# A change to a kernel

A Trainium2 kernel in raw Bass. Each change is traced through the code before it is run; then its result is given, and at the end why.

## The inputs

From the reference program:

~~~python
kernel_name = 'mk_hybrid_d1_jaxref_r8_f1d7cb'
~~~

The reference program's inputs, by name, type and shape:

~~~text
L0_attn_a_hidden_states: float32 [1, 2048, 256]
L0_attn_a_Wq: float32 [256, 384]
L0_attn_a_Wk: float32 [256, 384]
L0_attn_a_Wv: float32 [256, 384]
L0_attn_a_Wa: float32 [256, 6]
L0_attn_a_Wb: float32 [256, 6]
L0_attn_a_Wg: float32 [256, 384]
L0_attn_a_Wo: float32 [384, 256]
L0_attn_a_conv_q: float32 [384, 4]
L0_attn_a_conv_k: float32 [384, 4]
L0_attn_a_conv_v: float32 [384, 4]
L0_attn_a_rms_w: float32 [64]
L0_attn_b_Wq: float32 [256, 256]
L0_attn_b_Wkv: float32 [256, 64]
L0_attn_b_Wk: float32 [64, 256]
L0_attn_b_Wv: float32 [64, 256]
L0_attn_b_Wo: float32 [256, 256]
L0_ffn_gate_up_proj: float32 [8, 352, 256]
L0_ffn_down_proj: float32 [8, 256, 176]
L0_ffn_router_w: float32 [8, 256]
~~~

## The kernel

This version passes the check below. Parts that the changes do not touch are left out, as marked.

~~~python
from contextlib import ExitStack
import numpy as np
import concourse.bass as bass
from concourse import mybir
P = 128
F32 = mybir.dt.float32
F32R = mybir.dt.float32r
BF16 = mybir.dt.bfloat16
I32 = mybir.dt.int32
U32 = mybir.dt.uint32
ALU = mybir.AluOpType
ACT = mybir.ActivationFunctionType
AX = mybir.AxisListType
T, D = 2048, 256
KD = D // P
# ... lines 16 to 18 left out
PAD = 4
# ... lines 20 to 25 left out
SLOT_TILES = 23
HB, HD = 16, 16
LAT = 64
PERSIST = 16
WIN = PERSIST + 2 * P
HG = HB // 2
STK = 3 * HD
# ... lines 33 to 37 left out
def before(it, k=1, n=1):
    return it * n + k
def build(nc, t, out):
    ctx = ExitStack()
    with ctx:
        def sb(name, shape, dt=F32):
            return ctx.enter_context(nc.sbuf_tensor(name, shape, dt))
        def sem(name):
            return ctx.enter_context(nc.semaphore(name))
# ... lines 47 to 51 left out
        xTh = sb("xTh", [P, KD, PAD + T], F32R)
        xTl = sb("xTl", [P, KD, PAD + T], F32R)
# ... lines 54 to 60 left out
        bank = [ctx.enter_context(nc.psum_tensor(f"bank{i}", [P, 2, CH], F32)) for i in range(4)]
# ... lines 62 to 101 left out
        def tail_split_dve(dve, tl, it):
            dve.wait_ge(tl.xh_ready, now(it + tl.turn0))
            dve.tensor_tensor(xTl[:, :, bass.ds(it * CH + tl.base, CH)], psY[:],
                              xTh[:, :, bass.ds(it * CH + tl.base, CH)].bitcast(F32),
# ... lines 106 to 118 left out
        def tail_act(act, tl, it):
            act.wait_ge(tl.xT_ready, now(it + tl.turn0))
            act.activation(xTh[:, :, bass.ds(it * CH + tl.base, CH)], psY[:], ACT.Copy).then_inc(tl.xh_ready, 1)
# ... lines 122 to 128 left out
        with nc.Block() as block:
            @block.sync
            def _(sp):
                sp.dma_start(ident[:], t["ident"]).then_inc(consts_in, 16)
                for c in range(NCH):
                    tiles = slice(c * TPC, (c + 1) * TPC)
# ... lines 135 to 147 left out
            def _(dve):
# ... lines 149 to 152 left out
                for w in (xTh, xTl):
# ... lines 154 to 179 left out
        QS = stack_ctx.enter_context(nc.sbuf_tensor("b_QS", [P, HB // 2, 6 * P], F32R, side="right"))
        down = down_ctx.enter_context(nc.sbuf_tensor("f1_wd", [FK, 2, NE * 2 * FH], F32, side="right"))
        tl = Tail("N")
        recurrence(nc, ctx, rec_ctx, rec_wts, x, xn, xTh, xTl, yT, psY, bank, tl, credit, tail_stats_dve, tail_xn_dve, tail_split_dve,
# ... lines 184 to 189 left out
        common = (x, xn, xTh, xTl, stats, meanvar, vareps, rstd, minus_half, bank, sem)
        with ExitStack() as at_ctx:
            at = AttentionConstants(nc, at_ctx, t, QS, sem)
            experts(nc, m, down, back, *common, ffn_sems, ident, last=False, at=at)
# ... lines 194 to 196 left out
            attention(nc, at, m, down, back, *common, ident)
# ... lines 198 to 200 left out
def recurrence_weights(nc, ctx, far, prep, t, sem):
    def sb(name, shape, dt=F32):
        return ctx.enter_context(nc.sbuf_tensor(name, shape, dt))
    def fb(name, shape, dt=F32):
        return far.enter_context(nc.sbuf_tensor(name, shape, dt, side="right"))
# ... lines 206 to 217 left out
    def pb(name, shape, dt=F32):
        return prep.enter_context(nc.sbuf_tensor(name, shape, dt))
# ... lines 220 to 241 left out
    def load(sp):
        for dst, src in loads:
            sp.dma_start(dst, src).then_inc(a_in, 16)
# ... lines 245 to 282 left out
def recurrence(nc, octx, ctx, wts, x, xn, xTh, xTl, yT, psY, bank, tl, credit, tail_stats_dve, tail_xn_dve, tail_split_dve,
               tail_pool, tail_pe, tail_act, osem, ident, minus_half, m, down):
    wfh, wfl, wvh, wvl, wgh, wgl, woh, wol, wabh, wabl, sel, selr, headsum, convv, rmsw, sscale, (w, o, gate, sq) = wts
    with ctx:
        def sb(name, shape, dt=F32):
            return ctx.enter_context(nc.sbuf_tensor(name, shape, dt))
# ... lines 289 to 338 left out
        with nc.Block() as block:
            @block.tensor
            def _(pe):
                credit(pe, (vg_ready, NVG), (f_ready, 1), (ab_ready, 1), (beta_ready, 1), (alpha_ready, 1),
                       (ss_ready, 1), (rT_ready, 1), (rb_ready, 1), (tl.y_ready, 1), (tl.xT_ready, 1))
                def angles(it, u):
# ... lines 345 to 347 left out
                    for j in range(TAPS):
                        for k in range(KD):
                            cols = bass.ds(it * CH + PAD - TAPS + 1 + j, CH)
                            for wt, xx in ((wfh, xTh), (wfl, xTh), (wfh, xTl)):
# ... lines 352 to 356 left out
                def project(it, dst, wh, wl, c0, c1):
                    n = 0
                    for k in range(KD):
                        cols = bass.ds(it * CH + PAD, CH)
                        for wt, xx in ((wh, xTh), (wl, xTh), (wh, xTl)):
                            last = pe.matmul(dst, wt[:, k, c0:c1], xx[:, k, cols],
# ... lines 363 to 394 left out
                def squares(it):
                    for g in range(GT):
                        pe.wait_ge(sq_ready, now(it, g + 1, GT))
                        for i in range(TPC):
                            last = pe.matmul(psB[:, 0, i * HA:(i + 1) * HA], sq[:, g, i * P:(i + 1) * P],
                                             headsum[:, g // 2, 0:HA], start=g == 0 and i == 0, stop=g == GT - 1,
                                             skip_group_check=True)
# ... lines 402 to 435 left out
                for it in range(NCH):
# ... lines 437 to 452 left out
                    if it == ROUTED_AT:
                        pe.wait_ge(tl.xl_ready, now(it - 1))
                        pe_logits(pe, m, xTh, xTl, 0, psY[:, 0])
# ... lines 456 to 462 left out
                    if it == ROUTED_AT:
                        pe_ranks(pe, m, 0, 0, psB[:, 0])
# ... lines 465 to 521 left out
            def _(pool):
                credit(pool, (tl.rstd_ready, 1), (tl.vareps_ready, 1), (rms_ready, 1))
                pairs = [(i, c) for i in range(NTH) for c in range(2)]
# ... lines 525 to 662 left out
class Routed:
    def __init__(self, nc, octx, t, sem):
        def sb(name, shape, dt=F32):
            return octx.enter_context(nc.sbuf_tensor("f_" + name, shape, dt))
# ... lines 667 to 696 left out
        self.lg_ready, self.pre_ready = sem("f_lg"), sem("f_pre")
        self.route, self.ex_done = sem("f_route"), sem("f_ex")
        self.sent = [sem("f_sent0"), sem("f_sent1")]
        self.y_out = [sem(f"f_y_out{i}") for i in range(YB)]
# ... lines 701 to 704 left out
    def load(self, sp, t):
        sp.dma_start(self.r_raw[:], t["wr"].rearrange("(k p) m -> p k m", p=P)).then_inc(self.small_in, 16)
        sp.dma_start(self.t_raw[:], t["tri"]).then_inc(self.small_in, 16)
        sp.dma_start(self.lower[:], t["lower"].broadcast_to([P, NE * NE])).then_inc(self.small_in, 16)
        sp.dma_start(self.tile_index[:], t["tile"]).then_inc(self.small_in, 16)
        for k in range(KD):
            sp.dma_start(self.gu[:, k], t["wgu"][k * P:(k + 1) * P]).then_inc(self.w_in, 16)
        sp.wait_ge(self.prep, 1)
        for h in range(2):
            sp.dma_start(self.xs[h].rearrange("(t p) d -> p t d", p=P),
                         self.zero[:].unsqueeze(1).broadcast_to([P, SLOT_TILES, D])).then_inc(self.filled, 16)
    def load_down(self, sp, down):
        for k in range(2):
            sp.dma_start(down[:, k], self.wd_in_dram[k * FK:(k + 1) * FK]).then_inc(self.d_in, 16)
    def clear(self, dve):
        dve.memset(self.zero[:], 0.0).then_inc(self.prep, 1)
        dve.memset(self.ones[:], 1.0).then_inc(self.prep, 1)
        dve.memset(self.ones8[:], 1.0).then_inc(self.prep, 1)
    def prepare(self, dve):
        dve.wait_ge(self.small_in, 64)
        dve.tensor_copy(self.wr[:, :, 0], self.r_raw[:]).then_inc(self.prep, 1)
# ... lines 726 to 733 stand in the diff
NG = 2 * SLOT_TILES
TAKEN, RANKED, COPIED, EXPERTS_KNOWN, SLOTS_KNOWN, DIFF_KNOWN, SHARED = 2, 10, 12, 19, 29, 32, 35
def routed(turn, h, n):
    return (2 * turn + h) * SHARED + n
def tile_no(turn, j):
    return turn * NG + j
def unit_no(turn, c):
# ... lines 741 to 755 stand in the diff
    pe.matmul(dst[:, 0:NE * NTH], m.tri[:], chosen, start=True, stop=True)
    pe.matmul(dst[:, NE * NTH:2 * NE * NTH], m.ones[:], chosen, start=True, stop=True).then_inc(m.pre_ready, 1)
class Routing:
    def __init__(self, dve, m, turn, h):
        self.dve, self.m, self.turn, self.h, self.n = dve, m, turn, h, 0
    def step(self, ins):
        self.n += 1
        ins.then_inc(self.m.route, 1)
        self.dve.wait_ge(self.m.route, routed(self.turn, self.h, self.n))
    def take(self, src):
        dve, m = self.dve, self.m
        parts = src[:, 0:2 * NTH * NE].rearrange("p (t a e) -> p t a e", a=2, e=NE)
        dve.wait_ge(m.lg_ready, 2 * self.turn + self.h + 1)
        self.step(dve.tensor_copy(m.L[:], parts[:, :, 0]))
        self.step(dve.tensor_tensor(m.L[:], m.L[:], parts[:, :, 1], ALU.add))
        assert self.n == TAKEN
    def compare_equal(self):
        dve, m = self.dve, self.m
        by_e = m.L[:].unsqueeze(3).broadcast_to([P, NTH, NE, NE])
        by_j = m.L[:].unsqueeze(2).broadcast_to([P, NTH, NE, NE])
        low = m.lower[:].unsqueeze(1).broadcast_to([P, NTH, NE * NE])
        self.step(dve.tensor_tensor(m.cmp1[:].rearrange("p t (e j) -> p t e j", e=NE), by_j, by_e, ALU.is_ge))
        self.step(dve.tensor_tensor(m.cmp1[:], m.cmp1[:], low, ALU.mult))
    def compare(self):
        dve, m = self.dve, self.m
        by_e = m.L[:].unsqueeze(3).broadcast_to([P, NTH, NE, NE])
        by_j = m.L[:].unsqueeze(2).broadcast_to([P, NTH, NE, NE])
# ... lines 783 to 792 left out
    def take_counts(self, src):
        dve, m = self.dve, self.m
        dve.wait_ge(m.pre_ready, 2 * self.turn + self.h + 1)
        self.step(dve.tensor_copy(m.pre[:], src[:, 0:NE * NTH]))
        self.step(dve.tensor_copy(m.tot[:], src[:, NE * NTH:2 * NE * NTH]))
# ... lines 798 to 809 left out
    def slots(self):
# ... lines 811 to 813 left out
        self.step(dve.tensor_tensor(m.before_e[:], by_i(m.cum[:])[:, :, NTH - 1], m.cnt[:], ALU.subtract))
# ... lines 815 to 817 left out
        self.step(dve.tensor_tensor(m.slot[:], by_i(m.pre[:]), m.adj[:].unsqueeze(2).broadcast_to([P, NE, NTH]), ALU.add))
        self.step(dve.tensor_tensor(m.slot[:], m.slot[:], by_i(m.cum[:]), ALU.add))
        self.step(dve.tensor_tensor(m.prod[:], m.pick[:], m.slot[:].unsqueeze(1).broadcast_to([P, 2, NE, NTH]), ALU.mult))
# ... lines 821 to 823 left out
    def difference(self):
        dve, m = self.dve, self.m
        self.step(dve.tensor_tensor(m.prod[:], m.pick[:], m.L[:].rearrange("p i e -> p e i").unsqueeze(1)
                                    .broadcast_to([P, 2, NE, NTH]), ALU.mult))
# ... lines 828 to 830 left out
    def shares(self):
        dve, m, h = self.dve, self.m, self.h
        mine = slice(h * NTH, (h + 1) * NTH)
        self.n = DIFF_KNOWN
        dve.wait_ge(m.ex_done, 2 * self.turn + h + 1)
# ... lines 836 to 839 left out
def act_ratio(act, m, turn, h):
    act.wait_ge(m.route, routed(turn, h, DIFF_KNOWN))
    act.activation(m.ratio[:, h], m.diff[:, h], ACT.Exp).then_inc(m.ex_done, 1)
def pool_scatter(pool, m, xn, turn, h, i, c):
    if i == 0 and c == 0:
        pool.wait_ge(m.filled, 32)
        pool.wait_ge(m.route, routed(turn, h, SLOTS_KNOWN))
    pool.indirect_dma_start(m.xs[h], bass.IndirectOffsetOnAxis(m.slots[:, h, c, i:i + 1], 0), xn[:, h * NTH + i], None)\
        .then_inc(m.sent[h], 16)
def pool_gather(pool, m, back, turn, c):
    h, i, n = c // NTH, c % NTH, unit_no(turn, c)
    if i == 0:
        for r in range(YB):
            pool.wait_ge(m.y_out[r], 16 * uses(tile_no(turn, (h + 1) * SLOT_TILES), r, YB))
# ... lines 854 to 864 left out
def dve_mix(dve, m, back, xblk, turn, c):
    n = unit_no(turn, c)
# ... lines 867 to 882 left out
def pe_unit_transposed(pe, m, xn, ident, psZ, c, users=1):
# ... lines 884 to 886 left out
    for k in range(KD):
        mm = pe.transpose(psZ[:, k * P:(k + 1) * P], xn[:, c, k * P:(k + 1) * P], ident[:])
    mm.then_inc(m.xT_done, 1)
def act_unit_high(act, m, xTh, psZ, c):
    act.wait_ge(m.xT_done, c + 1)
    act.activation(xTh[:, :, c * P:(c + 1) * P], psZ[:, 0:D].rearrange("p (k c) -> p k c", k=KD), ACT.Copy).then_inc(m.xh_done, 1)
def dve_unit_low(dve, m, xTh, xTl, psZ, c):
    dve.wait_ge(m.xh_done, c + 1)
    dve.tensor_tensor(xTl[:, :, c * P:(c + 1) * P], psZ[:, 0:D].rearrange("p (k c) -> p k c", k=KD),
                      xTh[:, :, c * P:(c + 1) * P].bitcast(F32), ALU.subtract).then_inc(m.xl_done, 1)
def experts(nc, m, wd, back, x, xn, xTh, xTl, stats, meanvar, vareps, rstd, minus_half, bank, osem, sems, ident, last,
            at=None, out=None, stored=None):
    NT, TH = SLOT_TILES, NTH
    G = NG
    XB = 4
    turn = int(last)
# ... lines 903 to 907 left out
    with ctx:
        def sb(name, shape, dt=F32):
            return ctx.enter_context(nc.sbuf_tensor(f"f{turn + 1}_{name}", shape, dt))
# ... lines 911 to 915 left out
        yout = sb("yout", [P, YB, D])
        if at is not None:
            at.raw_in(sb("raw", [P, 1152]))
        psG, psH, psY = bank[0], bank[1], bank[2]
        psX, psZ = bank[3][:, 0], bank[3][:, 1]
# ... lines 921 to 925 left out
        def tiles(j):
            return tile_no(turn, j)
        def xblk(c):
            return x[:, c * D:(c + 1) * D]
        AT = {NT + 6 + 2 * c: c for c in range(TH)}
        STEPS = G + 3
        here = TH
        if last:
            AT.update({G + 6 + c: TH + c for c in range(TH)})
            STEPS = G + 6 + TH + 3
            here = NU
        with nc.Block() as block:
            @block.sync
            def _(sp):
                def load(j):
                    g = tiles(j)
                    sp.wait_ge(m.sent[j // NT], 256 * (turn + 1))
                    if g >= XB:
                        sp.wait_ge(tx_done, g - XB + 1)
                    sp.dma_start(xin[:, g % XB], m.xs[j // NT][j % NT * P:(j % NT + 1) * P]).then_inc(x_in[g % XB], 16)
                def store(j):
                    g = tiles(j)
# ... lines 948 to 954 stand in the diff
                    if 0 <= s - 2 < G:
                        store(s - 2)
                    if 0 <= s + 3 < G:
                        load(s + 3)
                    if last and s - 1 in AT:
                        c = AT[s - 1]
                        sp.wait_ge(m.x_new, unit_no(turn, c) + 1)
                        sp.dma_start(out[c * P:(c + 1) * P], xblk(c)).then_inc(stored, 16)
                if last:
                    sp.wait_ge(stored, 16 * NU)
            @block.gpsimd
            def _(pool):
                for i in range(TH):
                    for c in range(2):
                        pool_scatter(pool, m, xn, turn, 1, i, c)
                if at is not None:
                    at.pads(pool)
                for c in range(here):
                    if c % TH == 0:
                        for ahead in range(GB - 1):
                            pool_gather(pool, m, back, turn, c + ahead)
                    if c % TH + GB - 1 < TH:
                        pool_gather(pool, m, back, turn, c + GB - 1)
# ... lines 978 to 980 left out
            def _(pe):
# ... lines 982 to 989 left out
                def gate_up(j):
                    g = tiles(j)
                    if j % NT == 0:
                        pe.wait_ge(m.route, routed(turn, j // NT, EXPERTS_KNOWN))
# ... lines 994 to 1003 left out
                    g = tiles(j)
                    pe.wait_ge(hid_done, g + 1)
                    if g >= 2:
                        pe.wait_ge(hT_done, g - 1)
                    for k in range(2):
                        mm = pe.transpose(psH[0:FK, g % 2, k * P:(k + 1) * P], hid[:, g % 2, k * FK:(k + 1) * FK], ident[:])
                    mm.then_inc(th_done, 1)
                def down(j):
                    g = tiles(j)
                    e = offset.pop(j)
                    pe.wait_ge(hT_done, g + 1)
                    if j < 2:
                        pe.wait_ge(m.d_in, 32 * (turn + 1))
                    if g >= 2:
                        pe.wait_ge(y_done, g - 1)
                    for k in range(2):
                        mm = pe.matmul(psY[:, g % 2, 0:D], hT[:, g % 2, k * P:(k + 1) * P], wd[:, k, bass.ds(e, D)],
                                       start=k == 0, stop=k == 1)
                    mm.then_inc(dn_done, 1)
                x_transposed(0)
# ... lines 1024 to 1039 stand in the diff
                        pe_unit_transposed(pe, m, xn, ident, psZ, AT[s - 1])
            @block.scalar
            def _(act):
                def x_out(j):
                    g = tiles(j)
                    act.wait_ge(tx_done, g + 1)
                    if g >= 2:
                        act.wait_ge(gu_done, g - 1)
                    act.activation(xt[:, g % 2], psX[:, 0:D], ACT.Copy).then_inc(xt_done, 1)
                def silu(j):
                    g = tiles(j)
                    act.wait_ge(gu_done, g + 1)
                    if g >= 2:
                        act.wait_ge(hid_done, g - 1)
                    act.activation(act_g[:, g % 2], psG[:, g % 2, 0:FH], ACT.Silu).then_inc(silu_done, 1)
                def y_copy(j):
                    g = tiles(j)
                    act.wait_ge(dn_done, g + 1)
                    if g >= YB:
                        act.wait_ge(m.y_out[g % YB], 16 * (g // YB))
                    act.activation(yout[:, g % YB], psY[:, g % 2, 0:D], ACT.Copy).then_inc(y_done, 1)
                act_ratio(act, m, turn, 0)
                x_out(0)
                for s in range(STEPS):
# ... lines 1064 to 1069 left out
                    if s == SHARES_AT:
                        act_ratio(act, m, turn, 1)
                    if at is not None and s in WEIGHT_STEPS:
                        at.weight_high(act, WEIGHT_STEPS.index(s))
                    if not last and s - 1 in AT:
                        act_unit_high(act, m, xTh, psZ, AT[s - 1])
            @block.vector
            def _(dve):
# ... lines 1078 to 1082 left out
                    dve.tensor_tensor(hid[:, g % 2], act_g[:, g % 2], psG[:, g % 2, FH:2 * FH], ALU.mult).then_inc(hid_done, 1)
                def hidden_out(j):
                    g = tiles(j)
                    dve.wait_ge(th_done, g + 1)
                    if g >= 2:
                        dve.wait_ge(dn_done, g - 1)
                    dve.tensor_copy(hT[:, g % 2], psH[0:FK, g % 2, 0:2 * P]).then_inc(hT_done, 1)
                first, second = Routing(dve, m, turn, 0), Routing(dve, m, turn, 1)
                first.shares()
                for s in range(STEPS):
                    if s < G:
                        hidden(s)
                    if s in AT:
                        dve_mix(dve, m, back, xblk, turn, AT[s])
                        if last:
                            dve.wait_ge(m.x_new, unit_no(turn, AT[s]) + 1)
                        else:
                            dve_unit_stats(dve, m, stats, meanvar, xblk, AT[s])
                    if 0 <= s - 1 < G:
                        hidden_out(s - 1)
                    if not last and s in AT:
# ... lines 1104 to 1115 stand in the diff
                        second.experts()
                    if s == RANKS_AT + 2:
                        second.slots()
                    if s == RANKS_AT + 3:
                        second.difference()
                    if s == SHARES_AT + 1:
                        second.shares()
                    if at is not None and s - 1 in WEIGHT_STEPS:
                        at.weight_low(dve, WEIGHT_STEPS.index(s - 1))
                    if at is not None and s == WEIGHT_STEPS[-1] + 2:
                        at.constants(dve, ident)
def host_inputs(a):
    ev = np.arange(HV // 2) * 2
    E0 = np.concatenate([h * HV + ev for h in range(4)])
    E1 = np.concatenate([h * HV + ev for h in (4, 5)])
    cols_f = np.concatenate([E0, E1, E1])
    cols_v = np.concatenate([E0, E0 + 1, E1, E1 + 1, E1 + 1, E1])
    cols_g = cols_v[:GT * P]
    inv_freq = (np.float32(1.0) / np.float32(10000.0) ** (np.arange(0, HV, 2, dtype=np.float32) / np.float32(HV)))
    freq = (inv_freq[(cols_f % HV) // 2].astype(np.float64) / (2 * np.pi)).astype(np.float32)[None, :]
    g = lambda n: np.asarray(a["L0_attn_a_" + n])
# ... lines 1137 to 1173 left out
class AttentionConstants:
    names = ("bkv", "bq", "bk", "bv", "bo")
    def __init__(self, nc, ctx, t, QS, osem):
        def sb(name, shape, dt=F32):
            return ctx.enter_context(nc.sbuf_tensor("b_" + name, shape, dt))
# ... lines 1179 to 1187 left out
        self.eye8 = sb("eye8", [P, HB // 2, PERSIST], BF16)
        self.later = sb("later", [P, P], I32)
        self.QS, self.KS = QS, sb("KS", [P, HB // 2, 6 * P], F32R)
# ... lines 1191 to 1215 left out
    def constants(self, dve, ident):
# ... lines 1217 to 1219 left out
        dve.tensor_copy(self.eye8[:], ident[:, 0:PERSIST].unsqueeze(1).broadcast_to([P, HB // 2, PERSIST])).then_inc(self.masks_done, 1)
    def pads(self, pool):
        for rows in (slice(32, 64), slice(96, 128)):
            pool.memset(self.KS[rows].bitcast(F32), 1.0).then_inc(self.k_pads, 1)
        for rows in (slice(32, 64), slice(96, 128)):
            pool.memset(self.QS[rows].bitcast(F32), 0.0).then_inc(self.q_pads, 1)
        pool.wait_ge(self.k_pads, 2)
        pool.wait_ge(self.q_pads, 2)
def attention(nc, at, routing, down, back, x, xn, xTh, xTl, stats, meanvar, vareps, rstd, minus_half, bank, sem, ident):
    NB = T // P
    NHC = NB // 2
    RING = 6
    SLOTS = HB // 2
    NQUAD = SLOTS // 2
    HV1 = HD + 1
    CG = 32
    SCALE = HD ** -0.5
    LEAD = 2
    ctx = ExitStack()
    with ctx:
        def sb(name, shape, dt=F32):
            return ctx.enter_context(nc.sbuf_tensor("b_" + name, shape, dt))
        wh, wl, maskT, eye, eye8, later, QS, KS = at.wh, at.wl, at.maskT, at.eye, at.eye8, at.later, at.QS, at.KS
        wl_done, masks_done, q_pads, k_pads = at.wl_done, at.masks_done, at.q_pads, at.k_pads
        lath, latl = sb("lath", [LAT, 2 * P], F32R), sb("latl", [LAT, 2 * P], F32R)
# ... lines 1245 to 1251 stand in the diff
        prob = sb("prob", [P, 2, 2, 2 * 2 * P])
        pp = sb("pp", [P, 2 * P])
        m = sb("m", [P, 2, SLOTS])
        mp = sb("mp", [P, 2, SLOTS])
        nm = sb("nm", [P, 2, HB])
        nmT = sb("nmT", [HB, 2, P], F32R)
        rinv = sb("rinv", [P, HB])
        on = sb("on", [P, D])
        oTh, oTl = sb("oTh", [P, KD, P], F32R), sb("oTl", [P, KD, P], F32R)
        psS, psT = bank[0], bank[1]
        psO, psJ = bank[2][:, 0], bank[2][:, 1]
        psY, psX = bank[3][:, 0], bank[3][:, 1]
        own_s = psS[:].rearrange("p h (i w k) -> p h i w k", i=2, w=2)
        own_t = psT[:].rearrange("p h (i w k) -> p h i w k", i=2, w=2)
        o_heads = psX.rearrange("p (h s) -> p h s", s=CG)
        v_ones, kp_zero, vp_zero = sem("b_v_ones"), sem("b_kp_zero"), sem("b_vp_zero")
        kp_done, vp_in = sem("b_kp"), sem("b_vp_in")
        lat_ready, lath_done, latl_done = sem("b_lat"), sem("b_lath"), sem("b_latl")
        q_ready, qh_done, ql_done = sem("b_q"), sem("b_qh"), sem("b_ql")
        k_ready, kh_done, kl_done = sem("b_k"), sem("b_kh"), sem("b_kl")
# ... lines 1272 to 1285 left out
        def quad(n, u):
            return NQUAD * n + u
        def halves(n):
            return 96 * (n // 2 + 1)
        def ring(n):
            return slice((n % RING) * P, (n % RING + 1) * P)
        def ring2(hc):
            return slice((2 * hc % RING) * P, (2 * hc % RING + 2) * P)
        def xblk(b):
            return x[:, b * D:(b + 1) * D]
        NSTEP = NQUAD + 1
        PERIODS = NB + 4
        ROUTED_AT = NTH + LEAD + 2
        SEND = {}
        for i in range(NTH):
            for c in range(2):
                period, place = divmod(2 * i + c, 3)
# ... lines 1303 to 1311 left out
        UNIT = {step_of(2 + i): NTH + i for i in range(NTH)}
        UNIT_NORM = {step_of(3 + i): NTH + i for i in range(NTH)}
        UNIT_TURNED = {step_of(4 + i): NTH + i for i in range(NTH)}
        UNIT_LOW = {step_of(5 + i): NTH + i for i in range(NTH)}
        with nc.Block() as block:
            @block.sync
            def _(sp):
                def stack_q(hc):
# ... lines 1320 to 1322 left out
                    if hc >= 3:
                        sp.wait_ge(t_ready, quad(2 * hc - 5, NQUAD))
                    for half in range(2):
                        for blk, src in enumerate((qh, ql, qh)):
                            rows = slice(64 * half + HD * blk, 64 * half + HD * blk + HD)
                            sp.dma_start(QS[rows, :, ring2(hc)].bitcast(F32),
                                         src[64 * half:64 * half + 64].bitcast(F32)).then_inc(q_in[hc % 2], 16)
                def stack_k(hc):
# ... lines 1331 to 1333 left out
                    if hc >= 3:
                        sp.wait_ge(t_ready, quad(2 * hc - 4, NQUAD))
                    for half in range(2):
                        for blk, src in enumerate((kh, kh, kl)):
                            rows = slice(64 * half + HD * blk, 64 * half + HD * blk + HD)
                            sp.dma_start(KS[rows, :, ring2(hc)].bitcast(F32),
                                         src[64 * half:64 * half + 64].bitcast(F32)).then_inc(k_in[hc % 2], 16)
                def max_rows(n):
                    sp.wait_ge(nmt_done, n + 1)
                    for half in range(2):
                        row = 64 * half + 3 * HD
                        sp.dma_start(QS[row:row + 1, :, ring(n)].bitcast(F32),
                                     nmT[half * SLOTS:(half + 1) * SLOTS, n % 2].bitcast(F32)).then_inc(nm_in[n % 2], 16)
                stack_q(0)
                stack_k(0)
                sp.wait_ge(v_done, 1)
                sp.wait_ge(vp_zero, 1)
                for i in range(HB // 2):
                    c = i % 4 * CG
                    sp.dma_start(VP[i * PERSIST:(i + 1) * PERSIST, i // 4:NQUAD:2, c:c + HV1],
                                 V[0:PERSIST, 0].rearrange("p (g i) d -> p g i d", g=2)[:, :, i]).then_inc(vp_in, 16)
                for n in range(PERIODS):
                    if 0 <= n - 1 < NB:
                        max_rows(n - 1)
                    hc = n // 2 + 1
                    if hc < NHC and n % 2 == 0:
                        stack_q(hc)
                        stack_k(hc)
                sp.wait_ge(t_ready, quad(NB - 1, NQUAD))
                sp.wait_ge(tp_ready, NB - 1)
# ... lines 1364 to 1374 stand in the diff
                    pool.wait_ge(routing.got[c % GB], 32 * (c // GB + 1))
                for half in range(2):
# ... lines 1377 to 1388 stand in the diff
                        pool.wait_ge(routing.xn_done, NU)
                    pool.tensor_scalar(vareps[:, 0:1], meanvar[:, 0, 1:2], EPS, None, ALU.add).then_inc(ve_done, 1)
                    pool.wait_ge(ve_done, b + 1)
                    pool.wait_ge(xn_done, b)
                    pool.tensor_tensor(rstd[:, 0:1], vareps[:, 0:1], minus_half[:, 0:1], ALU.pow).then_inc(rstd_done, 1)
                def keep(b, u):
                    pool.wait_ge(e_done, quad(b, u + 1))
                    halves_of = prob[:, quad(b, u) % 2].rearrange("p h (i w k) -> p (h i) w k", i=2, w=2)
                    if b > 0:
                        pool.affine_select(halves_of[:, :, 0], halves_of[:, :, 0], [[0, 4], [-1, P]], ALU.is_gt, 0.0,
                                           base=0, channel_multiplier=1)
                    pool.affine_select(halves_of[:, :, 1], halves_of[:, :, 1], [[0, 4], [1, P]], ALU.is_ge, 0.0,
                                       base=0, channel_multiplier=-1).then_inc(kept, 1)
                for n in range(PERIODS):
                    b = n - LEAD
                    for u in range(NSTEP):
                        if 0 <= b < NB and u >= 1:
                            keep(b, u - 1)
                        for i, c in SEND.get((n, u), ()):
                            pool_scatter(pool, routing, xn, 1, 0, i, c)
                        if u == 1 and 0 <= n - 4 < NB:
                            rstd_of(n - 4)
                        if (n, u) in UNIT:
                            c = UNIT[n, u]
                            if c + GB - 1 < NU:
                                pool_gather(pool, routing, back, 0, c + GB - 1)
                            pool_deviation(pool, routing, vareps, meanvar, rstd, minus_half, c)
            @block.tensor
            def _(pe):
                def project(dst, name, c0, c1, hc):
                    n = 0
                    for k in range(KD):
                        for w, xx in ((wh, xTh), (wl, xTh), (wh, xTl)):
                            mm = pe.matmul(dst, w[name][:, k, c0:c1], xx[:, k, hc * 2 * P:(hc + 1) * 2 * P],
# ... lines 1423 to 1425 left out
                def task(what, hc):
                    if what == "lat":
# ... lines 1428 to 1433 left out
                        if hc == NHC // 2:
                            pe.wait_ge(routing.xl_done, NU)
# ... lines 1436 to 1467 left out
                def scores(n, u):
# ... lines 1469 to 1476 left out
                    if n == 0:
                        for half in range(2):
                            for i in range(2):
                                pe.matmul(own_s[:, half, i, 1], maskT[:, 1], eye[:], start=i == 0, stop=False,
                                          skip_group_check=True)
                    for i in range(2):
                        for half in range(2):
                            rows = slice(64 * half, 64 * half + STK)
                            q = QS[rows, 2 * u + i, ring(n)]
                            if n == 0:
                                mm = pe.matmul(own_s[:, half, i, 1], q, KS[rows, 2 * u + i, ring(n)],
                                               start=False, stop=True, skip_group_check=True)
                            elif n % RING == 0:
                                pe.matmul(own_s[:, half, i, 0], q, KS[rows, 2 * u + i, ring(n - 1)],
                                          start=True, stop=True)
                                mm = pe.matmul(own_s[:, half, i, 1], q, KS[rows, 2 * u + i, ring(n)],
                                               start=True, stop=True)
                            else:
                                both = slice(ring(n - 1).start, ring(n).stop)
                                mm = pe.matmul(psS[:, half, 2 * i * P:2 * (i + 1) * P], q, KS[rows, 2 * u + i, both],
                                               start=True, stop=True)
                    mm.then_inc(s_ready, 1)
# ... lines 1499 to 1505 stand in the diff
                        mm = pe.matmul(psS[:, 0, s * 2 * PERSIST:(s + 1) * 2 * PERSIST], QS[:, s, ring(n)],
                                       KP[:, s], start=n > 1, stop=True, skip_group_check=True)
                    mm.then_inc(sp_ready, 1)
                def transposed(b, u):
                    if u == 0:
                        if b == 0:
                            pe.wait_ge(nm_in[0], 32)
                        else:
                            pe.wait_ge(ep_done, b)
                    else:
                        pe.wait_ge(e_done, quad(b, u))
                    for i in range(2):
                        for w in range(2):
                            if b == 0 and w == 0:
                                continue
                            for half in range(2):
                                rows = slice(64 * half, 64 * half + 64)
                                mm = pe.matmul(own_t[:, half, i, w], KS[rows, 2 * u + i, ring(b - 1 + w)],
                                               QS[rows, 2 * u + i, ring(b)], start=True, stop=True)
                    mm.then_inc(t_ready, 1)
                def transposed_persist(b):
                    pe.wait_ge(nm_in[b % 2], 32 * (b // 2 + 1))
                    pe.wait_ge(e_done, quad(b, 0))
                    if b == 1:
                        for g in range(2):
# ... lines 1531 to 1539 stand in the diff
                        pe.wait_ge(pp_zero, 1)
                        pe.wait_ge(vp_in, 16 * HB // 2)
                    else:
                        pe.wait_ge(ep_done, b)
                        pe.wait_ge(ot_done, b)
                    for u in range(NQUAD):
                        g = u // 2
                        mm = pe.matmul(psO[:, u * P:(u + 1) * P], VP[:, u], pp[:, g * P:(g + 1) * P],
                                       start=u == 0, stop=True, skip_group_check=True)
                    mm.then_inc(vp_done, 1)
                def values(b, u):
                    if u == 0 and b % 2 == 0:
                        pe.wait_ge(v_done, b // 2 + 1)
                    pe.wait_ge(kept, quad(b, u + 1))
                    for w in range(2):
                        if b == 0 and w == 0:
                            continue
                        for i in range(2):
                            for half in range(2):
                                j = 2 * i + half
                                c = (2 * i + w) * P
                                mm = pe.matmul(psO[CG * j:CG * j + HV1, u * P:(u + 1) * P], V[:, (b - 1 + w) % RING, 4 * u + j],
                                               prob[:, quad(b, u) % 2, half, c:c + P],
                                               start=False, stop=True, skip_group_check=True)
                    mm.then_inc(pv_done, 1)
                def values_back(b):
                    pe.wait_ge(ot_done, b + 1)
                    if b == 0:
                        pe.wait_ge(routing.xl_done, NU)
                    else:
                        pe.wait_ge(on_done, b)
                    for u in range(NQUAD):
# ... lines 1572 to 1612 left out
                for n in range(PERIODS):
                    b = n - LEAD
                    for u in range(NSTEP):
                        if n < NB:
                            if u < NQUAD:
# ... lines 1618 to 1620 left out
                        if 0 <= b < NB:
                            if (n, u) == (ROUTED_AT, 1):
                                pe.wait_ge(routing.route, routed(1, 0, TAKEN))
                            if (n, u) == (ROUTED_AT + 1, 1):
                                pe.wait_ge(routing.route, routed(1, 0, COPIED))
# ... lines 1626 to 1629 left out
                            if (n, u) == (ROUTED_AT, 0):
                                pe.wait_ge(xl_done, NTH)
                                pe_logits(pe, routing, xTh, xTl, 0, psT[:, 1])
                            if (n, u) == (ROUTED_AT + 1, 0):
                                pe_ranks(pe, routing, 1, 0, psT[:, 1])
# ... lines 1635 to 1638 left out
                        if u == 0 and 0 <= b - 1 < NB:
                            values(b - 1, NQUAD - 1)
# ... lines 1641 to 1654 left out
                        if (n, u) in UNIT_TURNED:
                            c = UNIT_TURNED[n, u]
                            pe_unit_transposed(pe, routing, xn, ident, bank[3][:, c % 2], c, users=2)
            @block.scalar
            def _(act):
                def task(what, hc):
# ... lines 1661 to 1675 left out
                    else:
# ... lines 1677 to 1679 left out
                        if hc >= 3:
                            act.wait_ge(pv_done, quad(2 * hc - 4, NQUAD))
# ... lines 1682 to 1684 left out
                def expo(b, u):
# ... lines 1686 to 1688 left out
                    dst = prob[:, quad(b, u) % 2]
                    if b == 0:
                        ins = act.activation(dst.rearrange("p h (i w k) -> p h i w k", i=2, w=2)[:, :, :, 1],
                                             own_t[:, :, :, 1], ACT.Exp, scale=SCALE)
                    else:
                        ins = act.activation(dst, psT[:], ACT.Exp, scale=SCALE)
                    ins.then_inc(e_done, 1)
                def expo_persist(b):
                    act.wait_ge(tp_ready, b)
                    act.wait_ge(vp_done, b)
                    act.activation(pp[:], psT[:, 0, 0:2 * P], ACT.Exp, scale=SCALE).then_inc(ep_done, 1)
                def values_out(b):
                    act.wait_ge(pv_done, quad(b, NQUAD))
# ... lines 1702 to 1714 left out
                def tail_high(b):
                    act.wait_ge(xT_ready, b + 1)
                    act.activation(xTh[:, :, b * P:(b + 1) * P], psJ[:, 0:D].rearrange("p (k c) -> p k c", k=KD), ACT.Copy)\
# ... lines 1718 to 1721 left out
                for n in range(PERIODS):
                    b = n - LEAD
                    for u in range(NSTEP):
# ... lines 1725 to 1739 left out
                        if (n, u) in UNIT_TURNED:
                            c = UNIT_TURNED[n, u]
                            act_unit_high(act, routing, xTh, bank[3][:, c % 2], c)
            @block.vector
            def _(dve):
# ... lines 1745 to 1764 left out
                def maxima_persist(n):
                    if n >= 2:
                        dve.wait_ge(mt_ready, n - 1)
                    if n == 0:
                        dve.wait_ge(m_done, quad(0, NQUAD))
# ... lines 1770 to 1772 left out
                    dve.tensor_reduce(mp[:].rearrange("p h s -> p s h"),
                                      psS[:, 0, 0:2 * P].rearrange("p (s h c) -> p s h c", h=2, c=PERSIST),
# ... lines 1775 to 1805 left out
                def tail_low(b):
                    dve.wait_ge(xh_done, b + 1)
                    dve.tensor_tensor(xTl[:, :, b * P:(b + 1) * P], psJ[:, 0:D].rearrange("p (k c) -> p k c", k=KD),
                                      xTh[:, :, b * P:(b + 1) * P].bitcast(F32), ALU.subtract).then_inc(xl_done, 1)
                for what in ("lat", "q", "k"):
                    task(what, 0)
                for r in range(YB):
                    dve.wait_ge(routing.y_out[r], 16 * uses(tile_no(0, NG), r, YB))
                dve.memset(VP[:], 0.0).then_inc(vp_zero, 1)
                dve.memset(pp[:], 0.0).then_inc(pp_zero, 1)
                first = Routing(dve, routing, 1, 0)
                for n in range(PERIODS):
                    b = n - LEAD
                    for u in range(NSTEP):
                        if n < NB:
                            if u < NQUAD:
# ... lines 1822 to 1826 left out
                        if (n, u) == (ROUTED_AT, 0):
                            first.take(psT[:, 1])
# ... lines 1829 to 1832 left out
                        if (n, u) == (ROUTED_AT + 1, 0):
                            first.take_counts(psT[:, 1])
# ... lines 1835 to 1853 left out
                        if (n, u) in UNIT_LOW:
                            c = UNIT_LOW[n, u]
                            dve_unit_low(dve, routing, xTh, xTl, bank[3][:, c % 2], c)
                        if (n, u) in UNIT_NORM:
                            dve_unit_norm(dve, routing, xn, meanvar, rstd, xblk, UNIT_NORM[n, u])
                        if (n, u) in UNIT:
                            dve_mix(dve, routing, back, xblk, 0, UNIT[n, u])
                            dve_unit_stats(dve, routing, stats, meanvar, xblk, UNIT[n, u])
def attention_inputs(a):
# ... lines 1863 to 1866 left out
    heads = [g_ * 8 + half * 4 + j for j in range(4) for g_ in range(2) for half in range(2)]
# ... lines 1868 to 1882 left out
~~~

## The check

Each version is built for the chip and then run in the instruction-level simulator with its race detector on. The run must end, and the outputs must be finite and agree with the reference within bounds. A version can fail by a data race, a semaphore race, a deadlock, NaN or inf, wrong values, a read of memory that it has not written, or a refusal by the build. The simulator fills memory that was never written with NaN and refuses most reads of bytes that still belong to an earlier tile.

## Change 1, to the kernel above

~~~diff
--- before.py
+++ after.py
@@ -726,8 +726,8 @@
         dve.tensor_copy(self.tri[:], self.t_raw[:])
         dve.wait_ge(self.prep, 4)
         dve.tensor_tensor(self.wr[:, :, 1], self.r_raw[:], self.wr[:, :, 0].bitcast(F32), ALU.subtract)
-LOGITS_AT, RANKS_AT, SHARES_AT = 1, 5, 10
-WEIGHT_STEPS = (9, 10, 11, 12, 15)
+LOGITS_AT, RANKS_AT, SHARES_AT = 2, 9, 14
+WEIGHT_STEPS = (13, 15, 16, 17, 19)
 YB, GB = 3, 3
 NTH = T // P // 2
 NU = 2 * NTH
@@ -741,15 +741,16 @@
     return turn * NU + c
 def uses(n, i, ring):
     return (n - 1 - i) // ring + 1 if n > i else 0
-def pe_logits(pe, m, xTh, xTl, h, dst):
-    for i in range(NTH):
+def pe_logits(pe, m, xTh, xTl, h, dst, part=slice(0, NTH)):
+    for i in range(NTH)[part]:
         cols = slice((h * NTH + i) * P, (h * NTH + i + 1) * P)
         for k in range(KD):
             pe.matmul(dst[:, i * 2 * NE:(i + 1) * 2 * NE], xTh[:, k, cols], m.wr[:, k].rearrange("p a e -> p (a e)"),
                       start=k == 0, stop=True, skip_group_check=True)
             mm = pe.matmul(dst[:, i * 2 * NE:i * 2 * NE + NE], xTl[:, k, cols], m.wr[:, k, 0],
                            start=False, stop=True, skip_group_check=True)
-    mm.then_inc(m.lg_ready, 1)
+    if part.stop == NTH:
+        mm.then_inc(m.lg_ready, 1)
 def pe_ranks(pe, m, turn, h, dst):
     pe.wait_ge(m.route, routed(turn, h, RANKED))
     chosen = m.both[:].rearrange("p e i -> p (e i)")
@@ -948,7 +949,7 @@
                     sp.wait_ge(y_done, g + 1)
                     sp.dma_start(m.ys[j // NT][j % NT * P:(j % NT + 1) * P], yout[:, g % YB]).then_inc(m.y_out[g % YB], 16)
                 for s in range(-3, STEPS):
-                    if s == 4 and at is not None:
+                    if s == 9 and at is not None:
                         at.load(sp)
                     if s == WEIGHT_STEPS[3] and at is not None:
                         at.load_last(sp)
@@ -1024,16 +1025,16 @@
                 for s in range(STEPS):
                     if s < G:
                         gate_up(s)
-                    if s == LOGITS_AT:
-                        pe_logits(pe, m, xTh, xTl, 1, psZ)
-                    if s == RANKS_AT:
-                        pe_ranks(pe, m, turn, 1, psZ[:, P:2 * P])
                     if 0 <= s - 1 < G:
                         hid_transposed(s - 1)
                     if s + 1 < G:
                         x_transposed(s + 1)
                     if 0 <= s - 2 < G:
                         down(s - 2)
+                    if 0 <= s - LOGITS_AT < NTH // 2:
+                        pe_logits(pe, m, xTh, xTl, 1, psZ, slice(2 * (s - LOGITS_AT), 2 * (s - LOGITS_AT) + 2))
+                    if s == RANKS_AT:
+                        pe_ranks(pe, m, turn, 1, psZ[:, P:2 * P])
                     if not last and s - 1 in AT:
                         if AT[s - 1] == 0:
                             pe.wait_ge(m.route, routed(turn, 1, COPIED))
@@ -1104,12 +1105,12 @@
                         dve_unit_norm(dve, m, xn, meanvar, rstd, xblk, AT[s])
                     if not last and s - 1 in AT:
                         dve_unit_low(dve, m, xTh, xTl, psZ, AT[s - 1])
-                    if s == LOGITS_AT + 1:
+                    if s == RANKS_AT - 3:
                         second.take(psZ)
-                    if s == LOGITS_AT + 2:
+                    if s == RANKS_AT - 2:
                         second.compare_equal()
+                    if s == RANKS_AT - 1:
                         second.compare()
-                    if s == LOGITS_AT + 3:
                         second.choose()
                     if s == RANKS_AT + 1:
                         second.take_counts(psZ[:, P:2 * P])
@@ -1245,7 +1246,7 @@
         qh, ql = sb("qh", [P, KD, 2 * P], F32R), sb("ql", [P, KD, 2 * P], F32R)
         kh, kl = sb("kh", [P, KD, 2 * P], F32R), sb("kl", [P, KD, 2 * P], F32R)
         KP = sb("KP", [P, SLOTS, 2 * PERSIST], F32R)
-        KPT = sb("KPT", [P, SLOTS, P], F32R)
+        KPT = sb("KPT", [P, SLOTS, 2 * PERSIST])
         V = sb("V", [P, RING, HB, HV1])
         VP = sb("VP", [P, NQUAD, 4 * CG])
         OT = sb("OT", [P, NQUAD * P])
@@ -1364,11 +1365,13 @@
                 routing.load_down(sp, down)
             @block.gpsimd
             def _(pool):
+                for r in range(YB):
+                    pool.wait_ge(routing.y_out[r], 16 * uses(tile_no(0, NG), r, YB))
                 pool.memset(V[:], 1.0).then_inc(v_ones, 1)
                 for c in range(NTH, NTH + GB - 1):
                     pool_gather(pool, routing, back, 0, c)
                 pool.memset(KP[:].bitcast(F32), 0.0).then_inc(kp_zero, 1)
-                pool.memset(KPT[:].bitcast(F32), 0.0).then_inc(kp_zero, 1)
+                pool.memset(KPT[:], 0.0).then_inc(kp_zero, 1)
                 pool.wait_ge(k_in[0], 96)
                 pool.wait_ge(kp_zero, 2)
                 for c in range(NTH, NTH + GB - 1):
@@ -1377,12 +1380,9 @@
                     r = 64 * half
                     pool.tensor_copy(KP[r:r + STK, :, half * PERSIST:(half + 1) * PERSIST],
                                      KS[r:r + STK, :, 0:PERSIST]).then_inc(kp_done, 1)
-                    for i in range(NQUAD):
-                        c = (2 * i + half) * PERSIST
-                        pool.tensor_copy(KPT[r:r + STK + 1].rearrange("p (g i) c -> p g i c", g=2)[:, :, i, c:c + PERSIST],
-                                         KS[r:r + STK + 1].rearrange("p (g i) c -> p g i c", g=2)[:, :, i, 0:PERSIST])\
-                            .then_inc(kp_done, 1)
-                pool.wait_ge(kp_done, 2 * (NQUAD + 1))
+                    pool.tensor_copy(KPT[r:r + STK + 1, :, half * PERSIST:(half + 1) * PERSIST],
+                                     KS[r:r + STK + 1, :, 0:PERSIST].bitcast(F32)).then_inc(kp_done, 1)
+                pool.wait_ge(kp_done, 4)
                 def rstd_of(b):
                     pool.wait_ge(mv_done, b + 1)
                     if b == 0:
@@ -1499,7 +1499,7 @@
                 def scores_persist(n):
                     pe.wait_ge(m_done, quad(n, NQUAD))
                     if n == 1:
-                        pe.wait_ge(kp_done, 2 * (NQUAD + 1))
+                        pe.wait_ge(kp_done, 4)
                         pe.matmul(psS[:, 0, 0:2 * P], maskT[:, 1],
                                   eye[:, 0:PERSIST].unsqueeze(1).broadcast_to([P, HB, PERSIST]), start=True, stop=True)
                     for s in range(SLOTS):
@@ -1531,9 +1531,9 @@
                             pe.matmul(psT[:, 0, g * P:(g + 1) * P], eye8[:].rearrange("p i c -> p (i c)"), maskT[:, 1],
                                       start=g == 0, stop=True, skip_group_check=True)
                     for s in range(SLOTS):
-                        g = s // NQUAD
-                        mm = pe.matmul(psT[:, 0, g * P:(g + 1) * P], KPT[:, s], QS[:, s, ring(b)],
-                                       start=b > 1 and s % NQUAD == 0, stop=s % NQUAD == NQUAD - 1, skip_group_check=True)
+                        g, i = divmod(s, NQUAD)
+                        mm = pe.matmul(psT[CG * i:CG * (i + 1), 0, g * P:(g + 1) * P], KPT[:, s], QS[:, s, ring(b)].bitcast(F32),
+                                       start=b > 1, stop=True, skip_group_check=True)
                     mm.then_inc(tp_ready, 1)
                 def values_persist(b):
                     if b == 0:
~~~

### Trace

1. Hunks in order.
- Constants: LOGITS_AT/RANKS_AT/SHARES_AT go from 1, 5, 10 to 2, 9, 14. WEIGHT_STEPS becomes (13, 15, 16, 17, 19).
- `pe_logits`: takes `part`; `lg_ready` rises only when `part.stop == NTH`.
- sync in `experts`: `at.load` moves from s = 4 to s = 9; `load_last` follows WEIGHT_STEPS[3], now 17.
- tensor in `experts`: logits are split over steps and placed after `down`; ranks also move there. Touches psZ (bank[3][:, 1]).
- vector in `experts`: take, compare_equal and compare+choose are placed at RANKS_AT-3, -2 and -1.
- KPT: [P, 8, 128] F32R becomes [P, 8, 32] F32; later left-side buffers shift by 3072 bytes.
- gpsimd in `attention`: waits on `y_out` before `memset(V)`; KPT memset loses its bitcast.
- KPT fill: one copy per half; `kp_done` total 10 becomes 4.
- `scores_persist`: waits for 4.
- `transposed_persist`: 32-partition outputs, fp32 operands, start on each matmul when b > 1.

2. Logit pieces. NTH = 2048/128/2 = 8, so `0 <= s - LOGITS_AT < 4` gives s = 2, 3, 4, 5 with slices (0,2), (2,4), (4,6), (6,8). `range(NTH)[part]` gives absolute i, so the columns and `dst` ranges are those of the unsplit loop. Only s = 5 has stop 8, so `lg_ready` rises once per call. The other callers use the default stop of 8 and still increment.

3. Do the pieces keep their sums across other matmuls? Within one i the order is k=0 start, low add, k=1, low add, with nothing between. The next i's start clears the bits of the psZ bank, not its data, as the Trainium skill's PSUM page states, and each earlier i is already complete. `x_transposed` uses psX, the other half of bank[3]. Scores elsewhere write 512 fp32 columns per half of the same tensor kind, so a half is one 2 KiB bank. Gate, hidden and down use banks 0 to 2. No other engine reads psZ during s = 2..5, because `take` waits for `lg_ready`.

4. Does the late placement block anything? On tensor at s = 5, `hid_transposed(4)` needs `hid_done` 5 from vector step 4, and `down(3)` needs `hT_done` 4, also from vector step 4. Vector reaches `take` at s = 6, after `hidden(6)` and `hidden_out(5)`. Those need tensor step 6 work, which follows the s = 5 logits, and tensor does not need `take` there. At s = 9 tensor waits for RANKED = 10, which comes from `choose` on vector at s = 8. Vector at 8 needs `gate_up(8)` and `hid_transposed(7)`, both issued by tensor step 8. Then `take_counts` at vector s = 10 needs `pre_ready` from tensor s = 9. No cycle.

5. Routing counts. Calls remain take, compare_equal, compare, choose, counts, experts, slots, difference, in that order, so n is unchanged at every assertion. Steps are 6, 7, 8, 8, 10, 10, 11, 12. `act_ratio` at scalar s = 14 waits for DIFF_KNOWN from vector s = 12, and `shares` at vector s = 15 waits for `ex_done`. The ranks write psZ[:, P:2P] after RANKED, hence after `take` has read that bank. That ordering also rules out a bank collision.

6. Is the second half routed early enough? Slots are known at vector s = 11, and gpsimd then scatters 16 times, 256 in all. sync needs `sent[1]` for load(23) at s = 20, and tensor's `gate_up(23)` needs EXPERTS_KNOWN. Unit work begins at AT's first key, 29, so `pe_unit_transposed` reaches psZ at s = 30, after COPIED. Margins hold.

7. Weights. The high parts run at scalar s = 13, 15, 16, 17, 19 and the low parts at vector s = 14, 16, 17, 18, 20. The bodies of `load` and `load_last` are left out. Taking the strictest plausible need, sync at s = 17 would wait for the fourth low part at vector 18. By then loads through tile 19 are issued (s = 16). Tensor step 18 needs x tile 19 for `x_transposed(19)`, and that one is in. Stores through tile 14 are issued, so `y_copy(17)` can proceed. The old pair 12/13 had the same offsets. The fifth high part comes two steps after the fourth rather than three; scalar at 19 then waits on a DMA that depends on vector 18 only, and vector 18 needs `silu(18)`, already issued. `constants` falls at 21, after low part 20.

8. Space reuse in `attention`. After KPT every buffer starts 3072 bytes lower, exactly the size of `yout` (3·256·4). Last `yout` stores may still be in flight when `experts` ends, so which writers can land there? lath, latl, qh, ql, kh and kl precede KPT and keep their addresses. KP, KPT and V are first written by gpsimd, now behind `pool.wait_ge(routing.y_out[r], ...)` with uses(46, r, 3) = 16, 15, 15. These equal the stores per ring slot: 46 tiles over 3. VP, pp and m are written by vector behind its own wait. prob is written after `t_ready`, which needs `nm_in`, itself issued by sync after `vp_zero`. OT follows `pv_done`. V's scalar writes should follow `v_ones`; their waits are left out. All shifted buffers are covered, and the stores were issued in the earlier block, so the wait ends.

9. KPT contents. The memset clears all 128 partitions × 256 elements. The copies then fill rows 0..48, columns 0..15 and rows 64..112, columns 16..31, for all 8 slots, after `kp_zero` 2 and `k_in[0]` 96. Row 48 (and 112) is the 1.0 pad that pairs with the max row. Start partitions are 0 and 64, both operands are fp32 in SBUF, which gpsimd may touch. Two instructions per half over two halves give 4 increments, matching both printed waits. Tensor meets that wait in `scores_persist(1)` before it reads KPT in `transposed_persist(1)`. Could KS be overwritten while it is copied? `stack_k(3)` waits for `t_ready` quad(2, 4), which tensor reaches after the `kp_done` wait.

10. Output mapping. Before, key column c = (2i+half)·16 set the output partition. Now the output base is 32i and the column is half·16, giving 32i + 16·half: the same partition. s = 5 gives g = 1, i = 1, partitions 32..63, columns 128..255. i = 3 gives 96..127, so all four quadrants are written and `expo_persist` reads no hole. Rows of the other half are zero in KPT, so the 128-row contraction adds nothing foreign.

11. Accumulation bits. At b = 1 the mask matmul g = 0 clears and sets columns 0..127 on all quadrants, and g = 1 overwrites its clear columns and sets them. All eight slot matmuls then use start False and add. At b = 2, s = 0 starts in quadrant 0; s = 4 starts there again, clearing bits but leaving the data of columns 0..127. Each region receives just one matmul, so nothing partial is lost. Zero regions are per quadrant, so i = 1..3 do not touch each other.

12. Legality. KPT is F32 and QS is bitcast to F32, so the dtypes match. Stationary is [128, 32], moving is [128, 128], output is fp32 at a start partition of 0/32/64/96, the column tiles the Trainium skill's TensorE page allows. `values` already places fp32 products at CG*j. The bytes in QS are valid fp32, so precision does not fall. Different column tiles may write one bank, and all use the full row span, so no row-tile clash arises.

13. Weighing. No fault follows from the printed lines. The riskiest new access is gpsimd's `memset(V)` over bytes that late `yout` stores may still read; the new wait on `y_out` with 16, 15, 15 closes it. Next is the quadrant-wise persist product, closed by `start=b > 1` with one matmul per region. What stays unseen is the wait inside `load_last` and the hidden attention lines. The forecast is a pass.

Verdict before the run: it passes the check (chance of passing: 86 in 100).

### Result

The version passed the check. It also gave the right result on a Trainium2 chip.

## Why change 1 passed

A near version failed with a data race:

~~~text
RaceCondition: Single-core race (core 0)
WRITE(b_V) without proper synchronization with prior op READ(f1_yout) that updates f_y_out1 to 240, but this WRITE only waited on f_y_out1 >= 224. The prior op is SDMA packets on HWDGE queue of SP (qSPDynamicHW) engines 0,1,2,3,4,5,6,7,8,9,10,11,12,13,14,15 (#126 on engine 0).
Prior Instruction I-2142 :  SP DMACopy wait:S[f_y]>=44 out=[dt.float32@ys1_set+655360:[[256, 128], [1, 256]]] in=[dt.float32@f1_yout_set+256:[[768, 128], [1, 256]]] queue=qSPDynamicHW mode=Copy oob_is_err=True cce_op=AluOpType.bypass single_packet=False ant_dge_precooked=True  update:S[f_y_out1]+=16
[cut]
~~~

From that version to this one:

~~~diff
--- before.py
+++ after.py
@@ -1366,4 +1366,6 @@
             @block.gpsimd
             def _(pool):
+                for r in range(YB):
+                    pool.wait_ge(routing.y_out[r], 16 * uses(tile_no(0, NG), r, YB))
                 pool.memset(V[:], 1.0).then_inc(v_ones, 1)
                 for c in range(NTH, NTH + GB - 1):
~~~

The riskiest edit is the KPT resize. `[P, SLOTS, P]` to `[P, SLOTS, 2 * PERSIST]` cuts 4096 to 1024 bytes per partition, so V starts 3072 bytes lower, likely onto `yout` (3·256·4 = 3072).

Stores from `yout` can outlive the `experts` block. The nearest waits printed there are in `y_copy`, and `y_copy(43)` asks slot 1 for 16·14 = 224. Store 43, slot 1's last, raises `f_y_out1` to 240.

The near version shows exactly this. Its store writes `ys1_set+655360`, which is 20·128·256, tile 23 + 20 = 43. It waits for 44 and brings the semaphore to 240, while WRITE(b_V) is covered only to 224. `memset(V[:], 1.0)` stood before every final `y_out` wait on Pool.

The added loop waits for 16·16, 16·15, 16·15 = 256, 240, 240. KP and KPT were already protected: `pool_gather` at c = NTH has i = 0 and waits for the same totals before their memsets.

The rule comes from the message: a compute write must be synchronized with the DMA that reads those bytes, as by a wait for its full count. The DMA skill page agrees that only the full increment shows completion.

The persist product also holds: one matmul per quadrant and column range, so `start=b > 1` clears no partial sum.

The trace in hindsight. The forecast was right. Step 8 decided it: it derived the 3072-byte shift, asked whether late `yout` stores could meet the new writers, and closed V with the counts 16, 15, 15 times 16. The near version's message confirms that overlap and that wait.



Step 7 took a strictest guess at `load_last`, and step 8 left V's scalar writes open because their waits are left out; the pass settles both for the simulator, and the chip gave the right result as well. Steps 10 to 12, the quadrant outputs and fp32 operands, are borne out by both runs.

To carry over. When a buffer shrinks and later buffers slide down, find what the previous block kept in those bytes, and check that the first writer of each moved buffer waits for the full count of the last DMA that reads them, not a count one use short.
